# A change to a kernel

A Trainium2 kernel in raw Bass. Each change is traced through the code before it is run; then its result is given, and at the end why.

## The inputs

From the reference program:

~~~python
kernel_name = 'mk_sandwich_d2_jaxref_r8_7b5e5b'
~~~

The reference program's inputs, by name, type and shape:

~~~text
L0_attn_x: float32 [8, 256, 128]
L0_attn_w_qkv: float32 [384, 128]
L0_attn_w_out: float32 [128, 128]
L0_attn_b_out: float32 [128]
L0_attn_norm_g: float32 [1, 16, 1, 1]
L0_attn_norm_b: float32 [1, 16, 1, 1]
L0_ffn_Wqkv: float32 [6, 128, 3072]
L0_ffn_q_scale: float32 [6, 64]
L0_ffn_k_scale: float32 [6, 64]
L0_ffn_Wo: float32 [6, 1024, 128]
L0_ffn_ln_g: float32 [6, 128]
L0_ffn_ln_b: float32 [6, 128]
L0_ffn_W1: float32 [6, 128, 682]
L0_ffn_b1: float32 [6, 682]
L0_ffn_W2: float32 [6, 341, 128]
L0_ffn_b2: float32 [6, 128]
L1_attn_Wq: float32 [128, 128]
L1_attn_Wk: float32 [128, 128]
L1_attn_Wv: float32 [128, 128]
L1_attn_Wo: float32 [128, 128]
L1_attn_rel_emb: float32 [32, 16]
L1_ffn_gate_w: float32 [128, 8]
L1_ffn_gate_b: float32 [8]
L1_ffn_w1: float32 [8, 128, 512]
L1_ffn_b1: float32 [8, 512]
L1_ffn_w2: float32 [8, 512, 128]
L1_ffn_b2: float32 [8, 128]
~~~

## The kernel

This version passes the check below. Parts that the changes do not touch are left out, as marked.

~~~python
from contextlib import ExitStack
import concourse.bass as bass
from concourse import mybir
from concourse.alu_op_type import AluOpType as ALU
ACT = mybir.ActivationFunctionType
F32 = mybir.dt.float32
BF16 = mybir.dt.bfloat16
AX = mybir.AxisListType.X
P = 128
B, S, DIM, H = 8, 256, 128, 16
TOK = B * S
DEPTH = 6
ITEMS = DEPTH * B
DH = 64
PAIRS = H // 2
WIN = 32
NW = S // WIN
FF = int(DIM * 4 * 2 / 3)
# ... lines 19 to 34 left out
LN_S4 = LN_S3 + 3 * B
# ... lines 36 to 42 left out
JOBS = [job for y in range(4)
        for job in ((0, range(y, H, 4)), (1, range(y, H // 2, 4)), (1, range(H // 2 + y, H, 4)))]
NJ = len(JOBS)
LAG = 4
GATE_OPS, TAIL_OPS = 13, 6
def wait(eng, s, value):
    if not isinstance(value, int) or value > 0:
        eng.wait_ge(s, value)
def build(nc, a, out):
    ctx = ExitStack()
    with ctx:
        def sb(name, shape, dt=F32):
            return ctx.enter_context(nc.sbuf_tensor(name, shape, dt))
        def sem(name):
            return ctx.enter_context(nc.semaphore(name))
        bank = [ctx.enter_context(nc.psum_tensor(f"bank{i}", [P, 512], F32)) for i in range(3)]
        quad = ctx.enter_context(nc.psum_tensor("quad", [P, 4, 512], F32))
        sbank, obank = quad[:, 0:2, :], quad[:, 2:4, :]
        bank += [sbank[:, 0, :], sbank[:, 1, :]]
        lnbank = ctx.enter_context(nc.psum_tensor("lnbank", [P, 512], F32))
# ... lines 63 to 67 left out
        ident, onesm, blk = const("ident"), const("onesm"), const("blk")
        ident_bf = cbf[:, 0:P]
        maskv = cbf[:, P:].rearrange("p (r n) -> p r n", r=2)
        X = sb("X", [P, B, S])
        Z = sb("Z", [P, B, S])
        qk = sb("qk", [P, 16, 512])
# ... lines 74 to 96 left out
        n2m = sb("n2m", [P, H])
        qn = work[:, 1]
        t1 = work[:, 2]
        t2 = work[:, 3]
        rot = qk[:, 0:8, :]
# ... lines 102 to 108 stand in the diff
        hT = sb("hT", [P, 3, S])
        vflat = vp[:, :, :, :].rearrange("p w q n -> p (w q n)")
        qTf = qT[:, :, :].rearrange("p a t -> p (a t)")
        aoTf = aoT[:, :, :].rearrange("p a t -> p (a t)")
        kTf = kT[:, :, :].rearrange("p a t -> p (a t)")
# ... lines 114 to 120 left out
        bias = sb("bias", [P, H, S])
        sh = sb("sh", [P, 2, 512])
        px = sb("px", [P, 2, 512])
        pT = sb("pT", [P, 2, 512])
        ao = sb("ao", [P, 2, 512])
        biasf = bias[:, :, :].rearrange("p h t -> p (h t)")
        shf, pxf, pTf, aof = (t[:, :, :].rearrange("p a n -> p (a n)") for t in (sh, px, pT, ao))
        homes = ((biasf[:, 0:1024], biasf[:, 1024:2048], biasf[:, 2048:3072]),
                 (biasf[:, 3072:4096], qTf[:, 0:1024], qTf[:, 1024:2048]),
                 (shf, aoTf[:, 0:1024], aoTf[:, 1024:2048]),
# ... lines 131 to 140 left out
        mw2 = [f[:, 0:NE * EF // 2].rearrange("p (e c n) -> p e c n", e=NE // 2, c=4) for f in (kTf, tabf)]
        relv = sb("relv", [WIN, H])
        uh = sb("uh", [H, 384])
        relu_dram = nc.dram_tensor("rel_by_distance", [H, 384], F32)
        s3w = wqk[:, 0:5 * P]
# ... lines 146 to 157 stand in the diff
        mb1 = sb("mb1", [P, NE, 4])
        mb2 = sb("mb2", [P, NE, DIM])
        s4xn = (t1[:, 0, :], lnt[:, :])
        s4x = ao[:, 0, :]
        s4xt = (t1[:, 1, :], aoTf[:, 0:512])
# ... lines 163 to 166 left out
        cmp1, cmp2, cmp3 = (ge[:, i, :].rearrange("p (i n) -> p i n", i=4) for i in range(3))
        cmp4 = hT[:, 0, :].rearrange("p (i n) -> p i n", i=4)
# ... lines 169 to 179 left out
        ld_tables = sem("ld_tables")
        ld_const, ld_x, ld_s1, ld_vec = sem("ld_const"), sem("ld_x"), sem("ld_s1"), sem("ld_vec")
        ld_qk = [[sem(f"ld_{n}{half}") for half in range(2)] for n in "qk"]
        ld_v = sem("ld_v")
        ld_o, ld_w1, ld_w2 = sem("ld_o"), sem("ld_w1"), sem("ld_w2")
        ld_s3, ld_s4, ld_gate = sem("ld_s3"), sem("ld_s4"), sem("ld_gate")
        rel_in = sem("rel_in")
        stored = sem("stored")
        vp_cleared = sem("vp_cleared")
        cleared, tab_done, masks_cast = sem("cleared"), sem("tab_done"), sem("masks_cast")
        ln_mean, ln_d, ln_sq, ln_var, ln_eps, ln_rstd, ln_wide, ln_done = (
            sem("ln_" + n) for n in ("mean", "d", "sq", "var", "eps", "rstd", "wide", "done"))
        s1 = {n: sem("s1_" + n) for n in ("wt", "wts", "xt", "x", "qkv", "sb", "kv", "sb2", "g", "bd", "u", "pr", "n2",
                                          "n2m", "nr", "rn", "qg", "o", "os", "y", "ys", "x1")}
        z_ready = sem("z_ready")
        xs_ready = sem("xs_ready")
        p_full, v_full, t_full = sem("p_full"), sem("v_full"), sem("t_full")
        v_even = [sem("v_even0"), sem("v_even1")]
        v_done, t_done = sem("v_done"), sem("t_done")
        sq_done, n2_raw, n2_done, rn_done = sem("sq_done"), sem("n2_raw"), sem("n2_done"), sem("rn_done")
        parts_done, sum_done, rot_done = sem("parts_done"), sem("sum_done"), sem("rot_done")
        sc_full, po_full, hd_full, ct_full = sem("sc_full"), sem("po_full"), sem("hd_full"), sem("ct_full")
        mx_done, sh_done, px_done = sem("mx_done"), sem("sh_done"), sem("px_done")
        seeded = sem("seeded")
        pt_full, pt_done = sem("pt_full"), sem("pt_done")
        ot_full, ot_done = sem("ot_full"), sem("ot_done")
# ... lines 206 to 213 stand in the diff
        s1bank = bank + [obank[:, 0, :], obank[:, 1, :], lnbank]
        def group(stream, j):
            return stream[:, 2 * j:2 * j + 2, :].rearrange("p b t -> p (b t)")
        block = ctx.enter_context(nc.Block())
        @block.sync
        def _(sp):
# ... lines 220 to 224 left out
            for col, name in enumerate(("L0_attn_norm_g", "L0_attn_norm_b")):
# ... lines 226 to 233 left out
            def load_qk(l, kind, half):
                lo = kind * H * DH + half * 512
                sp.dma_start(wqk[:, lo:lo + 512], a["L0_ffn_Wqkv"][l, :, lo:lo + 512]).then_inc(ld_qk[kind][half], 16)
# ... lines 237 to 255 left out
            for half, t in ((0, b1a), (1, b1g)):
                for c in range(3):
                    n = P if c < 2 else FFR
                    lo = half * FF + c * P
                    sp.dma_start(t[0:n, c, :], a["L0_ffn_b1"][:, lo:lo + n].rearrange("l p -> p l"), allow_slow_non_contiguous=True).then_inc(ld_vec, 16)
            sp.wait_ge(s3["ub"], 1)
# ... lines 262 to 268 left out
            def load_xs(t, b, odd):
                if t < B:
                    sp.wait_ge(ln_done, unit1(b // 2, 2) + 1)
                else:
                    wait(sp, z_ready, t + 1)
                wait(sp, v_full, 4 * t - 4)
                sp.dma_start(xs[0:64, odd, WIN:KW], Z[0:64, b, :]).then_inc(xs_ready, 16)
                sp.dma_start(xs[64:P, odd, WIN + 1:KW], Z[64:P, b, 0:S - 1]).then_inc(xs_ready, 16)
# ... lines 277 to 342 left out
        def _(pe):
            def ln_mean_pe(src, w, u, b=lnbank):
                wait(pe, ln_done, u)
                nc.tensor.matmul(b[:, 0:w], onesm, src, start=True, stop=True).then_inc(ln_mean, 1)
            def ln_var_pe(w, u, b=lnbank):
                pe.wait_ge(ln_sq, u + 1)
                for i in range(w // P):
                    mm = nc.tensor.matmul(b[:, 2 * i:2 * i + 2], lnsq[:, i * P:i * P + P], onesm[:, 0:2], start=True, stop=True)
                mm.then_inc(ln_var, 1)
# ... lines 352 to 448 left out
            def projection(t, s, odd):
                r, half, kind = s // 4, (s // 2) % 2, s % 2
# ... lines 451 to 457 left out
                lo = kind * H * DH + half * 512
# ... lines 459 to 478 left out
            def scores(i, k):
# ... lines 480 to 482 left out
                for q in range(4):
                    for w in range(4):
                        lo = r * P + w * WIN
# ... lines 486 to 493 left out
            def turn_probs(i, k):
                pe.wait_ge(px_done, 4 * i + k + 1)
                wait(pe, ao_done, 4 * i + k)
# ... lines 497 to 499 left out
            def weigh(i, k):
# ... lines 501 to 504 left out
                wait(pe, ao_done, 4 * i + k)
                wait(pe, ot_done, 4 * i + k)
# ... lines 507 to 528 left out
            def hidden(i, c):
                if c == 0:
                    pe.wait_ge(ffn_in, i + 1)
                    pe.wait_ge(ld_w1, (i // B) * 16 + 16)
                else:
                    pe.wait_ge(h_done, 3 * i + c)
                n = P if c < 2 else FFR
                for half in range(2):
                    mm = nc.tensor.matmul(bank[2][0:n, half * S:half * S + S], w1[:, half * FF + c * P:half * FF + c * P + n],
                                          lnt[:, S:2 * S], start=True, stop=True)
                mm.then_inc(hd_full, 1)
            def contract(i):
                pe.wait_ge(h_done, 3 * i + 3)
                pe.wait_ge(ld_w2, (i // B) * 32 + 32)
                for c in range(3):
                    mm = nc.tensor.matmul(bank[2][:, 0:S], w2[:, c, :], hT[:, c, :], start=(c == 0), stop=(c == 2))
                mm.then_inc(ct_full, 1)
            def step(t, odd, p0, p1, p2, p3=True):
                i, f = t - 1, t - 2
                for s in range(8):
                    if p0:
                        projection(t, s, odd)
                    if s >= LAG and p0:
                        turn(t, s - LAG, s)
                    if s < LAG and p1:
# ... lines 554 to 561 stand in the diff
                        scores(t, 0)
                    if s in (2, 4, 6) and p1:
                        turn_out(i, s // 2 - 1)
                    if s == 0 and p2:
                        turn_out(f, 3)
                    if s % 2 == 0 and p1:
                        turn_probs(i, s // 2)
                    if s % 2 == 1 and p1:
                        weigh(i, s // 2)
                    if s in (3, 5, 7) and p0:
                        values(t, s // 2 - 1, odd)
                    if s == 1 and p1:
                        values(i, 3, 1 - odd)
                    if s == 0 and p2:
                        project_out(f)
                    if s == 1 and p2:
                        pe.wait_ge(xf_ready, f + 1)
# ... lines 579 to 584 stand in the diff
                        contract(f)
            pe.wait_ge(masks_cast, 1)
            pe.wait_ge(ln_done, LN_S2)
            nc.tensor.matmul(bank[3][:, :], ident_bf, maskv[:, 0, :], start=True, stop=True)
            nc.tensor.matmul(bank[4][:, :], ident_bf, maskv[:, 0, :], start=True, stop=True).then_inc(seeded, 1)
            step(0, 0, True, False, False, False)
# ... lines 591 to 598 left out
            def project3(b, k, u):
                wait(pe, s3["part"], 2 * b + k)
                if k == 0:
                    pe.wait_ge(ln_done, u + 2)
                if k < 2:
                    for n in range(2):
                        mm = nc.tensor.matmul(lnbank[:, n * S:n * S + S], s3w[:, (2 * k + n) * P:(2 * k + n) * P + P], s3xn,
                                              start=True, stop=True)
                else:
                    for n in range(2):
                        mm = nc.tensor.matmul(lnbank[:, n * P:n * P + P], s3xn[:, n * P:n * P + P], s3w[:, 4 * P:5 * P],
                                              start=True, stop=True)
                mm.then_inc(s3["proj"], 1)
# ... lines 612 to 618 stand in the diff
                    pe.wait_ge(z_ready, b + (ITEMS + 1))
                    wait(pe, s3["v"], b)
                    ln_mean_pe(Z[:, b, :], S, u)
                if slot in (1, 4):
                    ln_var_pe(S, u + slot // 4)
                if slot in (2, 5):
                    ln_wide_pe(S, u + slot // 5)
                if slot == 3:
                    pe.wait_ge(x2_ready, b + 1)
# ... lines 628 to 650 stand in the diff
                        rows = slice(WIN * g, WIN * g + WIN)
# ... lines 652 to 692 stand in the diff
            for slot in range(9):
                prepare(0, slot, LN_S3)
            scores3(0, 0, 0)
            step3(0, 0, True, False)
            for b in range(1, B - 2, 2):
# ... lines 698 to 705 stand in the diff
            def norm_input(g, slot):
                if g < B // 2:
                    if slot == 1:
                        ln_mean_pe(group(X, g), 512, g + LN_S4)
                    if slot == 2:
                        ln_var_pe(512, g + LN_S4)
                    if slot == 3:
                        ln_wide_pe(512, g + LN_S4)
            def up(g, e, c):
                n = 4 * e + c
                wait(pe, s4["relu"], 4 * NE * g + n - 1)
                nc.tensor.matmul(bank[2 + n % 2][:, :], mw1[:, e, c * P:c * P + P], s4xn[g % 2], start=True,
                                 stop=True).then_inc(s4["hf"], 1)
            def down(g, e):
                pe.wait_ge(s4["relu"], 4 * NE * g + 4 * e + 4)
                wait(pe, s4["ofr"], NE * g + e - 1)
# ... lines 722 to 729 left out
            for g in range(B // 2):
                pe.wait_ge(ln_done, g + (LN_S4 + 1))
# ... lines 732 to 747 left out
        def _(act):
# ... lines 749 to 753 left out
            nc.scalar.copy(w1t, bank[1][:, :]).then_inc(s1["wts"], 1)
# ... lines 755 to 758 left out
            def visit1(j, k):
                one, two = s1bank[2 * j], s1bank[2 * j + 1]
                if k == 0:
                    act.wait_ge(s1["xt"], j + 1)
                    nc.scalar.copy(group(X, j), one[:, :]).then_inc(s1["x"], 1)
                if k in NORMS1:
                    square1(j, NORMS1.index(k))
                if k == 4:
                    act.wait_ge(s1["qkv"], j + 1)
                    nc.scalar.copy(s1b[j], one[:, :])
                    nc.scalar.copy(s1kv[j][:, 0:2, :].rearrange("p i n -> p (i n)"), two[:, :]).then_inc(s1["sb"], 1)
                if k == 5:
                    act.wait_ge(s1["kv"], j + 1)
                    nc.scalar.copy(s1kv[j][:, 2:4, :].rearrange("p i n -> p (i n)"), one[:, :]).then_inc(s1["sb2"], 1)
# ... lines 773 to 775 left out
                if k == 10:
                    act.wait_ge(s1["o"], j + 1)
                    for bb in range(2):
                        last = nc.scalar.activation(s1a[j][:, bb * 256:bb * 256 + 256], one[:, bb * 256:bb * 256 + 256],
# ... lines 780 to 795 left out
            def take_turned(i, c, s):
                r, half, kind = c // 4, (c // 2) % 2, c % 2
# ... lines 798 to 801 left out
                if kind == 0:
                    last = nc.scalar.copy(qT[:, pairs, r * P:r * P + P], src)
                else:
                    lo = WIN + r * P
                    last = nc.scalar.copy(kT[:, pairs, lo:lo + P], src)
                last.then_inc(t_done, 1)
            def exps(i, k):
                act.wait_ge(sh_done, 4 * i + k + 1)
                wait(act, pt_full, 4 * i + k - 1)
                nc.scalar.activation(px[:, k % 2, :], sh[:, k % 2, :], ACT.Exp).then_inc(px_done, 1)
            def take_probs(i, k):
                act.wait_ge(pt_full, 4 * i + k + 1)
                wait(act, o_full, 4 * i + k - 1)
                nc.scalar.copy(pT[:, k % 2, :], obank[:, 0, :]).then_inc(pt_done, 1)
            def take_out(i, k):
                r, g = k // 2, k % 2
                act.wait_ge(ot_full, 4 * i + k + 1)
                if k == 0:
                    wait(act, po_full, i)
                nc.scalar.copy(aoT[:, 4 * g:4 * g + 4, r * P:r * P + P],
                               obank[:, 1, :].rearrange("p (a n) -> p a n", a=4)).then_inc(ot_done, 1)
            def gelu(i, c):
                n = P if c < 2 else FFR
                act.wait_ge(hd_full, 3 * i + c + 1)
                nc.scalar.activation(ge[0:n, c, :], bank[2][0:n, S:2 * S], ACT.Gelu,
                                     bias=b1g[0:n, c, bass.ds(i // B, 1)]).then_inc(ge_done, 1)
            def step(t, odd, p0, p1, p2, p3=True):
                i, f = t - 1, t - 2
                for s in range(8):
# ... lines 831 to 844 left out
                    if s == 1 and p2:
                        act.wait_ge(z1_done, f + 1)
                        nc.scalar.copy(xf[0:64, :], Z[0:64, f % B, :])
                        nc.scalar.copy(xf[64:P, 1:S], Z[64:P, f % B, 0:S - 1]).then_inc(xf_ready, 1)
# ... lines 849 to 871 left out
            def prepare(b, odd, slot, u):
                if slot in (0, 3):
                    ln_sq_act(S, u + slot // 3)
                if slot == 8:
                    act.wait_ge(s3["proj"], 3 * b + 3)
                    wait(act, s3["pv"], NJ * b - NJ)
# ... lines 878 to 917 stand in the diff
            step3(0, 0, True, False)
            for b in range(1, B - 2, 2):
# ... lines 920 to 926 stand in the diff
                if g < B // 2:
                    wait(act, s4["xt"], g)
                    nc.scalar.copy(s4x, group(X, g)).then_inc(s4["xc"], 1)
            def squares_out(g):
                act.wait_ge(s4["t"], TAIL_OPS * g + 3)
                nc.scalar.activation(ysq, yc, ACT.Square).then_inc(s4["ysq"], 1)
            act.wait_ge(x3_ready, B)
            ln_sq_act(512, LN_S4)
            token_sources(0)
            for g in range(B // 2):
# ... lines 937 to 939 left out
                nc.scalar.copy(s4xt[g % 2], bank[1][:, :]).then_inc(s4["xts"], 1)
                act.wait_ge(s4["d"], GATE_OPS * g + 3)
                nc.scalar.activation(pe_[:, :, :], lh[:, :, :], ACT.Exp).then_inc(s4["ex"], 1)
                for n in range(4 * NE):
                    act.wait_ge(s4["hf"], 4 * NE * g + n + 1)
                    nc.scalar.activation(h1[:, (n // 4) % 2, n % 4, :], bank[2 + n % 2][:, :], ACT.Relu,
                                         bias=mb1[:, n // 4, n % 4:n % 4 + 1]).then_inc(s4["relu"], 1)
# ... lines 947 to 952 left out
        def _(dve):
            tt, red = nc.vector.tensor_tensor, nc.vector.tensor_reduce
            def ln_d_dve(src, w, u, b=lnbank):
                dve.wait_ge(ln_mean, u + 1)
                tt(lnd[:, 0:w], src, b[:, 0:w], ALU.subtract).then_inc(ln_d, 1)
            def ln_eps_dve(w, u, b=lnbank):
                dve.wait_ge(ln_var, u + 1)
                nc.vector.tensor_scalar(lnv[:, 0:w // P], b[:, 0:2 * (w // P)].rearrange("p (i o) -> p i o", o=2)[:, :, 0],
                                        1e-5, None, ALU.add).then_inc(ln_eps, 1)
            def ln_out_dve(dst, w, u, b=lnbank):
                dve.wait_ge(ln_wide, u + 1)
                tt(dst, lnd[:, 0:w], b[:, 0:w], ALU.mult).then_inc(ln_done, 1)
# ... lines 965 to 975 left out
            tt(uh[:, :], bank[2][0:H, 0:384], const("neg")[0:H, :], ALU.add).then_inc(s3["ub"], 1)
# ... lines 977 to 979 left out
            def eps1(j, n, b):
                dve.wait_ge(ln_var, unit1(j, n) + 1)
                nc.vector.tensor_scalar(s1lnv[:, j, :], b[:, 0:8].rearrange("p (i o) -> p i o", o=2)[:, :, 0],
                                        1e-5, None, ALU.add).then_inc(ln_eps, 1)
            def out1(dst, j, n, b):
                dve.wait_ge(ln_wide, unit1(j, n) + 1)
                tt(dst, s1c[j], b[:, :], ALU.mult).then_inc(ln_done, 1)
# ... lines 987 to 1027 left out
            def tables(k):
                scale = scales[:, k, :, :]
                tt(tab[:, :, 2 * k, :, :], rotc[:, 2 * k].unsqueeze(1).broadcast_to([P, DEPTH, 2, DH]),
                   scale.unsqueeze(2).broadcast_to([P, DEPTH, 2, DH]), ALU.mult)
                for lo, other in ((0, DH // 2), (DH // 2, 0)):
                    last = tt(tab[:, :, 2 * k + 1, :, lo:lo + DH // 2],
# ... lines 1034 to 1051 left out
            def heads(ap):
                return ap.rearrange("p (h d) -> p h d", d=DH)
            def parts(t, c):
                r, kind = c // 4, c % 2
                dve.wait_ge(sq_done, 8 * t + c + 1)
                wait(dve, t_full, 8 * t + c - 7)
                wait(dve, sum_done, 4 * t + c // 2 - 1)
                both = slice(c, swapped_of(c) + 1, swapped_of(c) - c)
                table = tab[:, bass.ds(t // B, 1), 2 * kind:2 * kind + 2, r, :].rearrange("p l o d -> p o l d")
                tt(qk[:, both, :].rearrange("p o (h d) -> p o h d", d=DH),
                   heads(bank[c % 2][:, :]).unsqueeze(1).broadcast_to([P, 2, PAIRS, DH]),
                   table.broadcast_to([P, 2, PAIRS, DH]), ALU.mult).then_inc(parts_done, 1)
            def norms(t, m):
                lo = square_of(2 * m)
                wait(dve, rn_done, 4 * t + m - 1)
                red(n2[:, m % 2, :], qk[:, lo:lo + 2, :].rearrange("p a (h d) -> p (a h) d", d=DH), AX, ALU.add).then_inc(n2_raw, 1)
            def by_pair(ap):
                return ap.rearrange("p (q o n) -> p o q n", o=2, n=DH)
            def shift_scores(i, k):
# ... lines 1071 to 1073 left out
                red(m, sc, AX, ALU.max).then_inc(mx_done, 1)
                dve.wait_ge(mx_done, 4 * i + k + 1)
                wait(dve, px_done, 4 * i + k - 1)
                tt(by_pair(sh[:, k % 2, :]), sc, m.unsqueeze(3).broadcast_to([P, 2, 4, DH]), ALU.subtract).then_inc(sh_done, 1)
# ... lines 1078 to 1083 left out
            def divide_out(i, k):
# ... lines 1085 to 1088 left out
                nc.vector.reciprocal(r, o[:, :, :, DH]).then_inc(rd_done, 1)
                dve.wait_ge(rd_done, 4 * i + k + 1)
                wait(dve, ot_full, 4 * i + k - 1)
                tt(by_pair(ao[:, b, :]), o[:, :, :, 0:DH], r.unsqueeze(3).broadcast_to([P, 2, 4, DH]),
                   ALU.mult).then_inc(ao_done, 1)
            def add_attention(i):
                dve.wait_ge(po_full, i + 1)
                z = Z[:, i % B, :]
                tt(z, z, bank[2][:, 0:S], ALU.add).then_inc(z1_done, 1)
            def scale_norm(i):
                l = bass.ds(i // B, 1)
                ln_out_dve(lnt[:, 0:S], S, LN_S2 + i, bank[2])
                dve.wait_ge(ln_done, i + (LN_S2 + 1))
                nc.vector.tensor_scalar(lnt[:, S:2 * S], lnt[:, 0:S], lng[:, l], lnb[:, l], ALU.mult, ALU.add).then_inc(ffn_in, 1)
            def gate(i, c):
# ... lines 1104 to 1106 left out
                nc.vector.scalar_tensor_tensor(out=hT[0:n, c, :], in0=bank[2][0:n, 0:S], scalar=b1a[0:n, c, l],
                                               in1=ge[0:n, c, :], op0=ALU.add, op1=ALU.mult).then_inc(h_done, 1)
            def add_feed_forward(i):
                dve.wait_ge(ct_full, i + 1)
                z = Z[:, i % B, :]
                nc.vector.scalar_tensor_tensor(out=z, in0=bank[2][:, 0:S], scalar=b2c[:, bass.ds(i // B, 1)], in1=z, op0=ALU.add,
                                               op1=ALU.add).then_inc(z_ready, 1)
            def step(t, odd, p0, p1, p2, p3=True):
                i, f = t - 1, t - 2
                for s in range(8):
                    if s == 0 and p3:
                        add_feed_forward(t - 3)
                    if s == 1 and p2:
                        add_attention(f)
                    if s == 3 and p2:
                        ln_eps_dve(S, LN_S2 + f, bank[2])
                    if s == 2 and p2:
                        ln_d_dve(xf[:, :], S, LN_S2 + f, bank[2])
                    if s == 7 and p2:
# ... lines 1126 to 1137 stand in the diff
                        seed(t, 0)
                    if s % 2 == 1 and p0:
                        norms(t, s // 2)
                    if s == 5 and p2:
                        gate(f, 0)
                    if s % 2 == 1 and p1:
# ... lines 1144 to 1154 left out
            def prepare(b, odd, slot, u):
# ... lines 1156 to 1160 left out
                if slot == 2:
                    ln_out_dve(lnt[:, 0:S], S, u)
                    dve.wait_ge(ln_done, u + 1)
                    tt(x, x, lnt[:, 0:S], ALU.add).then_inc(x2_ready, 1)
                if slot == 3:
                    dve.wait_ge(x2_ready, b + 1)
                    ln_d_dve(x, S, u + 1)
                if slot == 5:
                    wait(dve, s3["v"], b)
                    ln_out_dve(s3xn, S, u + 1)
                if slot in (6, 7):
                    n = slot - 6
                    dve.wait_ge(s3["proj"], 3 * b + n + 1)
                    tt(s3part[:, n, :], lnbank[:, :], const("rope")[:, 512 * n:512 * n + 512], ALU.mult).then_inc(s3["part"], 1)
                    dve.wait_ge(s3["part"], 2 * b + n + 1)
                    if n == 0:
                        wait(dve, s3["qm"], b)
# ... lines 1178 to 1220 stand in the diff
            step3(0, 0, True, False)
            for b in range(1, B - 2, 2):
# ... lines 1223 to 1229 stand in the diff
            def norm_input(g, slot):
                if g < B // 2:
                    if slot == 0:
                        ln_d_dve(group(X, g), 512, g + LN_S4)
                    if slot == 1:
                        ln_eps_dve(512, g + LN_S4)
                    if slot == 2:
                        ln_out_dve(s4xn[g % 2], 512, g + LN_S4)
# ... lines 1238 to 1283 left out
            def result(g):
# ... lines 1285 to 1288 left out
                tt(outs, yn, s4xt[g % 2], ALU.add).then_inc(s4["out"], 1)
# ... lines 1290 to 1314 left out
        def _(pool):
# ... lines 1316 to 1318 left out
            def rotate(t, m):
                pair = rot[:, 2 * m:2 * m + 2, :]
                lo = swapped_of(2 * m)
# ... lines 1322 to 1360 left out
            for k in (0, 2):
# ... lines 1362 to 1364 left out
                last = nc.gpsimd.tensor_copy(dst[:, :, 1, :], src[:, :, 0, :])
            last.then_inc(s3["w"], 1)
            def mask_q(b, odd):
                pool.wait_ge(s3["qk"], 2 * b + 1)
                wait(pool, s3["full"], 4 * b - 4)
                for r in range(2):
                    back = s3q.rearrange("p (r t) -> p r t", r=2)[:, r, ::-1]
                    last = tt(qm[:, odd, :, r * P:r * P + P], back.unsqueeze(1).broadcast_to([P, 4, P]),
# ... lines 1373 to 1406 left out
def constants():
# ... lines 1408 to 1416 left out
    half = np.arange(0, DH, 2, dtype=f)
# ... lines 1418 to 1423 left out
    scale = base[None, :] ** power[:, None]
    scale = np.concatenate([scale, scale], -1).astype(f)
# ... lines 1426 to 1450 left out
    hidden = np.where((key > q) | (key < q - WIN), -1e30, 0.0)
# ... lines 1452 to 1455 left out
    first[0:WIN] = np.tile(own_first(np.where(key < 0, -1e30, hidden)), (1, PAIRS))
# ... lines 1457 to 1477 left out
~~~

## The check

Each version is built for the chip and then run in the instruction-level simulator with its race detector on. The run must end, and the outputs must be finite and agree with the reference within bounds. A version can fail by a data race, a semaphore race, a deadlock, NaN or inf, wrong values, a read of memory that it has not written, or a refusal by the build. The simulator fills memory that was never written with NaN and refuses most reads of bytes that still belong to an earlier tile.

## Change 1, to the kernel above

~~~diff
--- before.py
+++ after.py
@@ -102,7 +102,7 @@
         qT = sb("qT", [P, PAIRS, S])
         kT = sb("kT", [P, PAIRS, KW])
         vp = sb("vp", [P, NW, PAIRS, VB])
-        mx = sb("mx", [P, 2, PAIRS])
+        mx = sb("mx", [P, 3, PAIRS])
         rd = sb("rd", [P, 2, PAIRS])
         aoT = sb("aoT", [P, PAIRS, S])
         ge = sb("ge", [P, 3, S])
@@ -146,12 +146,15 @@
         s3wo = wv[:, 0:4 * P].rearrange("p (g n) -> p g n", g=4)
         s3xn = t1[:, 0, 0:S]
         s3part = qn
-        dn, rdn = (sb(n, [P, 2, 4]) for n in ("dn", "rdn"))
+        dn, rdn = (sb(n, [P, 2, 2, 2, 4]) for n in ("dn", "rdn"))
         s3q, s3k = t1[:, 1, 0:S], (t1[:, 1, S:2 * S], t1[:, 0, S:2 * S])
         qm = rotf[:, 0:8 * S].rearrange("p (o y t) -> p o y t", o=2, y=4)
         vs = qTf[:, 0:4 * H * WIN].rearrange("p (o i h n) -> p o i h n", o=2, i=2, h=H)
         s3ot = aoTf[:, 0:4 * S].rearrange("p (y t) -> p y t", y=4)
         s3y = aoTf[:, 4 * S:5 * S]
+        s3px = (px[:, 0, :], px[:, 1, :], ao[:, 0, :])
+        s3sh = (sh[:, 0, :], sh[:, 1, :], ao[:, 1, :])
+        s3raw = [t.rearrange("p c t -> p (c t)")[:, 0:2 * S] for t in (ge[:, :, :], hT[:, :, :])]
         mw1 = vflat[:, 0:NE * EF].rearrange("p (e f) -> p e f", e=NE)
         gw = sb("gw", [P, NE])
         gb = sb("gb", [P, NE])
@@ -206,8 +209,8 @@
         o_full, rd_done, ao_done = sem("o_full"), sem("rd_done"), sem("ao_done")
         z1_done, xf_ready, ffn_in = sem("z1_done"), sem("xf_ready"), sem("ffn_in")
         ge_done, h_done = sem("ge_done"), sem("h_done")
-        s3 = {n: sem("s3_" + n) for n in ("w", "proj", "part", "qk", "qm", "v", "full", "add", "mx", "px", "pn", "rdn",
-                                          "ptf", "pts", "pv", "ot", "y", "ys", "u", "ub")}
+        s3 = {n: sem("s3_" + n) for n in ("w", "proj", "part", "qk", "qm", "v", "full", "mx", "px", "rdn", "raw",
+                                          "rdw", "ptf", "pts", "pv", "ot", "y", "ys", "u", "ub")}
         x2_ready, x3_ready = sem("x2_ready"), sem("x3_ready")
         s4 = {n: sem("s4_" + n) for n in ("gate", "xc", "xt", "xts", "d", "ex", "hf", "relu", "of", "ofr", "om", "acc",
                                           "ysq", "t", "rs", "out")}
@@ -554,8 +557,8 @@
                         turn(i, s + 8 - LAG, s, not p0)
                     if s == 4 and p2:
                         ln_wide_pe(S, LN_S2 + f, bank[2])
-                    if s in (5, 6) and p2:
-                        hidden(f, s - 5)
+                    if s == 6 and p2:
+                        hidden(f, 1)
                     if s in (0, 2, 4) and p1:
                         scores(i, s // 2 + 1)
                     if s == 6 and p0:
@@ -579,6 +582,8 @@
                         ln_mean_pe(xf[:, :], S, LN_S2 + f, bank[2])
                     if s == 2 and p2:
                         ln_var_pe(S, LN_S2 + f, bank[2])
+                    if s == 5 and p2:
+                        hidden(f, 0)
                     if s == 6 and p2:
                         hidden(f, 2)
                     if s == 7 and p2:
@@ -612,7 +617,7 @@
             def out3(b):
                 pe.wait_ge(s3["ot"], 2 * b + 2)
                 for g in range(4):
-                    mm = nc.tensor.matmul(lnbank[:, 0:S], s3wo[:, g, :], s3ot[:, g, :], start=(g == 0), stop=(g == 3))
+                    mm = nc.tensor.matmul(lnbank[:, S:2 * S], s3wo[:, g, :], s3ot[:, g, :], start=(g == 0), stop=(g == 3))
                 mm.then_inc(s3["y"], 1)
             def prepare(b, slot, u):
                 if slot == 0:
@@ -628,23 +633,24 @@
                     ln_mean_pe(X[:, b, :], S, u + 1)
                 if slot in (6, 7, 8):
                     project3(b, slot - 6, u)
-            def finish(b, slot, u, after_v):
-                if slot == 9:
-                    pe.wait_ge(s3["v"], b + 3 if after_v else B)
+            def finish(b, slot, u):
+                if slot == 8:
+                    wait(pe, s3["part"], min(2 * b + 4, 2 * B))
                     pe.wait_ge(ln_done, u)
                     out3(b)
+                if slot == 9:
+                    pe.wait_ge(s3["ys"], b + 1)
+                    wait(pe, s3["v"], min(b + 2, B))
+                    ln_mean_pe(s3y, S, u)
                 if slot == 10:
-                    pe.wait_ge(s3["ys"], b + 1)
-                    ln_mean_pe(s3y, S, u)
+                    ln_var_pe(S, u)
                 if slot == 11:
-                    ln_var_pe(S, u)
-                if slot == 12:
                     ln_wide_pe(S, u)
             def scores3(b, odd, y):
                 if y == 0:
                     pe.wait_ge(s3["qk"], 2 * b + 2)
                     pe.wait_ge(s3["qm"], b + 1)
-                wait(pe, s3["add"], NJ * b + 3 * y)
+                wait(pe, s3["mx"], NJ * b + 3 * y)
                 for r in range(2):
                     w = P * (r + 1)
                     for g in range(4):
@@ -652,41 +658,59 @@
                         mm = nc.tensor.matmul(quad[:, g, P * r:P * r + w], qm[rows, odd, y, r * P:r * P + P],
                                               s3k[odd][rows, 0:w], start=True, stop=True)
                 mm.then_inc(s3["full"], 1)
-            def attend(b, odd, m):
-                if 2 <= m <= NJ + 1:
-                    n = m - 2
-                    pe.wait_ge(s3["pn"], NJ * b + n + 1)
-                    wait(pe, s3["pts"], NJ * b + n)
-                    for q in range(4):
-                        mm = nc.tensor.transpose(bank[2][:, q * P:q * P + P], px[:, n % 2, q * P:q * P + P], ident)
-                    mm.then_inc(s3["ptf"], 1)
-                if m >= 3:
-                    n = m - 3
-                    r, heads = JOBS[n]
-                    y = n // 3
-                    pe.wait_ge(s3["pts"], NJ * b + n + 1)
-                    if n == 0:
-                        pe.wait_ge(s3["v"], b + 1)
-                    if n in (0, 6):
-                        wait(pe, s3["ot"], 2 * b - 1 + n // 6)
-                    lo = (y % 2) * S + r * P
-                    for kb in range(r + 1):
-                        for x, h in enumerate(heads):
-                            row, q = WIN * (h // 4), x * (r + 1) + kb
-                            mm = nc.tensor.matmul(bank[y // 2][row:row + WIN, lo:lo + P], vs[:, odd, kb, h, :],
-                                                  pT[:, n % 2, q * P:q * P + P], start=(kb == 0), stop=(kb == r))
-                    mm.then_inc(s3["pv"], 1)
+            def turn3(n):
+                pe.wait_ge(s3["px"], n + 1)
+                wait(pe, s3["pts"], n)
+                for q in range(4):
+                    mm = nc.tensor.transpose(bank[2][:, q * P:q * P + P], s3px[n % 3][:, q * P:q * P + P], ident)
+                mm.then_inc(s3["ptf"], 1)
+            def weigh3(n):
+                b, m = n // NJ, n % NJ
+                r, heads = JOBS[m]
+                y = m // 3
+                pe.wait_ge(s3["pts"], n + 1)
+                if m == 0:
+                    pe.wait_ge(s3["v"], b + 1)
+                if m in (0, 6):
+                    wait(pe, s3["ot"], 2 * b - 1 + m // 6)
+                lo = (y % 2) * S + r * P
+                for kb in range(r + 1):
+                    for x, h in enumerate(heads):
+                        row, q = WIN * (h // 4), x * (r + 1) + kb
+                        mm = nc.tensor.matmul(bank[y // 2][row:row + WIN, lo:lo + P], vs[:, b % 2, kb, h, :],
+                                              pT[:, n % 2, q * P:q * P + P], start=(kb == 0), stop=(kb == r))
+                mm.then_inc(s3["pv"], 1)
+            def spread_inverses(b, half):
+                pe.wait_ge(s3["rdn"], 2 * b + half + 1)
+                pe.wait_ge(s3["raw"], 2 * b + half + 1)
+                for y in range(2):
+                    for r in range(2):
+                        lo = y * S + r * P
+                        for g in range(4):
+                            mm = nc.tensor.matmul(bank[half][WIN * g:WIN * g + WIN, lo:lo + P],
+                                                  rdn[:, half, y, r, g:g + 1].broadcast_to([P, WIN]), ident, start=True, stop=True)
+                mm.then_inc(s3["rdw"], 1)
             def step3(b, odd, next_batch, batch_before):
                 u = 3 * b + (LN_S3 + 1)
-                for m in range(NJ + 3):
-                    attend(b, odd, m)
+                for m in range(NJ if next_batch else NJ + 4):
+                    n = NJ * b + m
+                    if 2 <= n <= NJ * B + 1:
+                        turn3(n - 2)
+                    if 3 <= n <= NJ * B + 2:
+                        weigh3(n - 3)
                     if next_batch:
                         prepare(b + 1, m, u if batch_before else LN_S3 + 2)
                     if batch_before:
-                        finish(b - 1, m, u + 2 if next_batch else u, next_batch)
+                        finish(b - 1, m, u + 2 if next_batch else u)
+                    if m == 3 and batch_before:
+                        spread_inverses(b - 1, 1)
+                    if m == 9:
+                        spread_inverses(b, 0)
+                    if m == 15:
+                        spread_inverses(b, 1)
                     if m in (2, 5, 8):
                         scores3(b, odd, m // 3 + 1)
-                    if m == NJ + 2 and next_batch:
+                    if m == NJ - 1 and next_batch:
                         scores3(b + 1, 1 - odd, 0)
             pe.wait_ge(ld_s3, 16 * 7)
             pe.wait_ge(s3["w"], 1)
@@ -698,8 +722,8 @@
                 step3(b, 1, True, True)
                 step3(b + 1, 0, True, True)
             step3(B - 1, 1, False, True)
-            for slot in range(9, 13):
-                finish(B - 1, slot, LN_S4 - 1, False)
+            for slot in range(8, 12):
+                finish(B - 1, slot, LN_S4 - 1)
             pe.wait_ge(ld_gate, 64)
             pe.wait_ge(ld_s4, 16 * (NE + 1))
             pe.wait_ge(x3_ready, B)
@@ -878,40 +902,50 @@
                     nc.scalar.copy(vs[:, odd, :, :, 0:HD], lnbank[:, 0:2 * P].rearrange("p (i h d) -> p i h d", i=2, h=H))\
                         .then_inc(s3["v"], 1)
             def finish(b, slot, u):
+                if slot == 8:
+                    act.wait_ge(s3["y"], b + 1)
+                    nc.scalar.copy(s3y, lnbank[:, S:2 * S]).then_inc(s3["ys"], 1)
                 if slot == 9:
-                    act.wait_ge(s3["y"], b + 1)
-                    nc.scalar.copy(s3y, lnbank[:, 0:S]).then_inc(s3["ys"], 1)
-                if slot == 10:
                     ln_sq_act(S, u)
-            def attend(b, m):
-                if 2 <= m <= NJ + 1:
-                    act.wait_ge(s3["ptf"], NJ * b + m - 1)
-                    wait(act, s3["pv"], NJ * b + m - 3)
-                    nc.scalar.copy(pT[:, m % 2, :], bank[2][:, :]).then_inc(s3["pts"], 1)
-                if m < NJ:
-                    r, heads = JOBS[m]
-                    w = P * (r + 1)
-                    act.wait_ge(s3["mx"], NJ * b + m + 1)
-                    wait(act, s3["ptf"], NJ * b + m - 1)
-                    for n in range(len(heads)):
-                        last = nc.scalar.activation(px[:, m % 2, n * w:n * w + w], sh[:, m % 2, n * w:n * w + w], ACT.Exp,
-                                                    bias=mx[:, m % 2, n:n + 1], accum_out=dn[:, m % 2, n:n + 1])
-                    last.then_inc(s3["px"], 1)
-            def take_out3(b, odd, n):
-                act.wait_ge(s3["pv"], NJ * b + 6 * n + 6)
-                wait(act, s3["y"], b)
-                nc.scalar.copy(aoTf[:, 512 * n:512 * n + 512].rearrange("p (c t) -> p c t", c=4),
-                               bank[n][:, :].rearrange("p (c t) -> p c t", c=4)[:, :, ::-1]).then_inc(s3["ot"], 1)
+            def take_turned3(n):
+                act.wait_ge(s3["ptf"], n + 1)
+                wait(act, s3["pv"], n - 1)
+                nc.scalar.copy(pT[:, n % 2, :], bank[2][:, :]).then_inc(s3["pts"], 1)
+            def exps3(b, m):
+                n = NJ * b + m
+                r, heads = JOBS[m]
+                w = P * (r + 1)
+                act.wait_ge(s3["mx"], n + 1)
+                wait(act, s3["ptf"], n - 2)
+                if m in (0, 6):
+                    wait(act, s3["rdn"], 2 * b - 1 + m // 6)
+                for x, h in enumerate(heads):
+                    g = h // 4
+                    last = nc.scalar.activation(s3px[n % 3][:, x * w:x * w + w], s3sh[n % 3][:, x * w:x * w + w], ACT.Exp,
+                                                bias=mx[:, n % 3, x:x + 1], scale=-1.0,
+                                                accum_out=dn[:, m // 6, (m // 3) % 2, r, g:g + 1])
+                last.then_inc(s3["px"], 1)
+            def take_raw(b, half):
+                act.wait_ge(s3["pv"], NJ * b + 6 * half + 6)
+                wait(act, s3["ot"], 2 * b - 1 + half)
+                nc.scalar.copy(s3raw[half].rearrange("p (c t) -> p c t", c=4),
+                               bank[half][:, :].rearrange("p (c t) -> p c t", c=4)[:, :, ::-1]).then_inc(s3["raw"], 1)
             def step3(b, odd, next_batch, batch_before):
                 u = 3 * b + (LN_S3 + 1)
-                for m in range(NJ + 3):
-                    attend(b, m)
+                for m in range(NJ if next_batch else NJ + 3):
+                    n = NJ * b + m
                     if next_batch:
                         prepare(b + 1, 1 - odd, m, u if batch_before else LN_S3 + 2)
                     if batch_before:
                         finish(b - 1, m, u + 2 if next_batch else u)
-                    if m in (10, 14):
-                        take_out3(b, odd, m // 14)
+                    if m < NJ:
+                        exps3(b, m)
+                    if 2 <= n <= NJ * B + 1:
+                        take_turned3(n - 2)
+                    if m == 2 and batch_before:
+                        take_raw(b - 1, 1)
+                    if m in (8, 14):
+                        take_raw(b, m // 14)
             act.wait_ge(s3["w"], 1)
             for slot in range(9):
                 prepare(0, 0, slot, LN_S3)
@@ -920,7 +954,7 @@
                 step3(b, 1, True, True)
                 step3(b + 1, 0, True, True)
             step3(B - 1, 1, False, True)
-            for slot in range(9, 13):
+            for slot in range(8, 12):
                 finish(B - 1, slot, LN_S4 - 1)
             act.wait_ge(ld_gate, 64)
             def token_sources(g):
@@ -1126,12 +1160,13 @@
                         gate(f, 2)
                     if p0:
                         parts(t, s)
-                    if s == 4 and p2:
-                        scale_norm(f)
                     if s == 6 and p2:
                         gate(f, 1)
                     if s in (0, 2, 4) and p1:
                         shift_scores(i, s // 2 + 1)
+                    if s == 4 and p2:
+                        scale_norm(f)
+                    if s in (0, 2, 4) and p1:
                         seed(i, s // 2 + 1)
                     if s == 6 and p0:
                         shift_scores(t, 0)
@@ -1178,43 +1213,53 @@
                     tt((s3q, s3k[odd])[n], s3part[:, n, 0:S], s3part[:, n, S:2 * S], ALU.add).then_inc(s3["qk"], 1)
             def finish(b, slot, u):
                 x = X[:, b, :]
+                if slot == 9:
+                    ln_d_dve(s3y, S, u)
                 if slot == 10:
-                    ln_d_dve(s3y, S, u)
+                    ln_eps_dve(S, u)
                 if slot == 11:
-                    ln_eps_dve(S, u)
-                if slot == 12:
                     ln_out_dve(lnt[:, 0:S], S, u)
                     dve.wait_ge(ln_done, u + 1)
                     tt(x, x, lnt[:, 0:S], ALU.add).then_inc(x3_ready, 1)
-            def attend(b, m):
-                r, hs = JOBS[m]
+            def shift3(b, m):
+                n = NJ * b + m
+                r, heads = JOBS[m]
                 w = P * (r + 1)
                 dve.wait_ge(s3["full"], 4 * b + m // 3 + 1)
-                wait(dve, s3["px"], NJ * b + m - 1)
-                part = sh[:, m % 2, :].rearrange("p (h n) -> p h n", n=w)
-                groups = (slice(0, 4), slice(0, 2), slice(2, 4))[m % 3]
-                tt(part, quad[:, groups, P * r:P * r + w], bias[:, hs[0]:hs[-1] + 1:4, S - w:S], ALU.add).then_inc(s3["add"], 1)
-                dve.wait_ge(s3["add"], NJ * b + m + 1)
-                red(mx[:, m % 2, 0:len(hs)], part, AX, ALU.max, negate=True).then_inc(s3["mx"], 1)
-            def normalise3(b, m):
-                r, hs = JOBS[m]
-                n = len(hs)
-                dve.wait_ge(s3["px"], NJ * b + m + 1)
-                nc.vector.reciprocal(rdn[:, m % 2, 0:n], dn[:, m % 2, 0:n]).then_inc(s3["rdn"], 1)
-                dve.wait_ge(s3["rdn"], NJ * b + m + 1)
-                part = px[:, m % 2, :].rearrange("p (h n) -> p h n", h=n)
-                tt(part, part, rdn[:, m % 2, 0:n].unsqueeze(2).broadcast_to([P, n, P * (r + 1)]), ALU.mult).then_inc(s3["pn"], 1)
+                wait(dve, s3["px"], n - 2)
+                for x, h in enumerate(heads):
+                    last = nc.vector.tensor_tensor_reduce(out=s3sh[n % 3][:, x * w:x * w + w], in0=quad[:, h // 4, P * r:P * r + w],
+                                                          in1=bias[:, h, S - w:S], scale=-1.0, scalar=3e38, op0=ALU.add,
+                                                          op1=ALU.min, accum_out=mx[:, n % 3, x:x + 1])
+                last.then_inc(s3["mx"], 1)
+            def invert(b, half):
+                dve.wait_ge(s3["px"], NJ * b + 6 * half + 6)
+                wait(dve, s3["rdw"], 2 * b - 1 + half)
+                flat = [t[:, half].rearrange("p y r g -> p (y r g)") for t in (rdn, dn)]
+                nc.vector.reciprocal(flat[0], flat[1]).then_inc(s3["rdn"], 1)
+            def divide3(b, half):
+                dve.wait_ge(s3["rdw"], 2 * b + half + 1)
+                wait(dve, s3["y"], b)
+                tt(aoTf[:, 512 * half:512 * half + 512].rearrange("p (c t) -> p c t", c=4),
+                   s3raw[half].rearrange("p (c t) -> p c t", c=4),
+                   bank[half][:, :].rearrange("p (c t) -> p c t", c=4)[:, :, ::-1], ALU.mult).then_inc(s3["ot"], 1)
             def step3(b, odd, next_batch, batch_before):
                 u = 3 * b + (LN_S3 + 1)
-                for m in range(NJ + 3):
+                for m in range(NJ if next_batch else NJ + 4):
                     if m < NJ:
-                        attend(b, m)
-                    if 1 <= m <= NJ:
-                        normalise3(b, m - 1)
+                        shift3(b, m)
+                    if m == 2 and batch_before:
+                        invert(b - 1, 1)
+                    if m in (8, 14):
+                        invert(b, m // 14)
                     if next_batch:
                         prepare(b + 1, 1 - odd, m, u if batch_before else LN_S3 + 2)
                     if batch_before:
                         finish(b - 1, m, u + 2 if next_batch else u)
+                    if m == 3 and batch_before:
+                        divide3(b - 1, 1)
+                    if m in (9, 15):
+                        divide3(b, m // 15)
             dve.wait_ge(rel_in, 16)
             for slot in range(9):
                 prepare(0, 0, slot, LN_S3)
@@ -1223,7 +1268,7 @@
                 step3(b, 1, True, True)
                 step3(b + 1, 0, True, True)
             step3(B - 1, 1, False, True)
-            for slot in range(9, 13):
+            for slot in range(8, 12):
                 finish(B - 1, slot, LN_S4 - 1)
             dve.wait_ge(ld_gate, 64)
             dve.wait_ge(x3_ready, B)
~~~

### Trace

1. Hunks in order.
- `mx` grows to three slots.
- `dn`, `rdn` become [P,2,2,2,4]. New views: `s3px` (px0, px1, ao0), `s3sh` (sh0, sh1, ao1), `s3raw` (first 512 columns of `ge`, `hT`).
- `s3` loses "add", "pn" and gains "raw", "rdw".
- PE stage 2: `hidden(f, 0)` moves to the end of s=5.
- `out3` writes `lnbank[:, S:2*S]`.
- PE `finish` moves to slots 8–11 with new waits; `scores3` waits on "mx".
- PE `attend` becomes `turn3`, `weigh3`, `spread_inverses` (bank 0/1); `step3` runs 12 slots, 16 for the last batch.
- ACT `finish` moves to slots 8, 9; new `take_turned3`, `exps3`, `take_raw`.
- DVE stage 2: `scale_norm` moves behind `shift_scores` at s=4.
- DVE `finish` moves to slots 9–11; new `shift3`, `invert`, `divide3`.
- Tail loops become `range(8, 12)`.

2. Stage 2 reorder. `hidden(f,0)` waits `ffn_in >= i+1`, raised by `scale_norm` at DVE s=4, which waits on `ln_wide` from PE s=4. PE issues `ln_wide_pe` and then `scores(i,3)` at s=4, so the `shift_scores` now in front of `scale_norm` is fed before PE reaches s=5. `gate(f,0)` at DVE s=5 follows `norms`, which needs `sq_done` only. The bodies of `seed` and the remaining PE waits are left out. No cycle shows in the printed lines.

3. `quad` reuse. `scores3(b,y)` waits `mx >= 12b+3y`: all jobs of earlier y are done. "mx" is raised once per `shift3`, on the last reduce. `shift3` waits `full >= 4b+m//3+1`. For b=0, m=2, PE waits for mx≥3; DVE jobs 0–2 need full≥1 and px≥0. Closed in both directions.

4. Three-slot rings. `shift3(n)` overwrites `s3sh[n%3]` and `mx[:, n%3]`, last read by `exps3(n-3)`, which raises px to n-2: `wait(dve, s3["px"], n - 2)`. `exps3(n)` overwrites `s3px[n%3]`, read by `turn3(n-3)`: `ptf >= n-2` matches. `turn3(n)` waits `pts >= n` for bank 2. `take_turned3(n)` waits `pv >= n-1` for `pT[n%2]`. The last trips are n=97 for `turn3(95)` and n=98 for `weigh3(95)`, both inside the guards. The sign works out: sh = -(s+bias), mx = min = -max, and Exp with scale -1 and bias mx gives exp(s+bias-max).

5. `dn` and `rdn`. Jobs 0–5 cover y=0,1, r=0 (g 0–3) and r=1 (g 0–1, 2–3), so all 16 entries of a half are written before `invert` (`px >= 12b+6half+6`). `exps3` at m=6 waits `rdn >= 2b`, raised by `invert(b-1,1)` at DVE m=2: correct. At m=0 it waits `rdn >= 2b-1`, raised by `invert(b-1,0)`. `invert` waits `rdw >= 2b-1+half`, the earlier spread of the same half. The reduce builder and the step-0 stationary operand `broadcast_to([P, WIN])` are new; the Trainium skill does not say whether either is refused.

6. Banks 0/1. The chain is `weigh3` → pv → `take_raw` → raw → `spread_inverses` → rdw → `divide3` → ot → next `weigh3` (m=0 waits 2b-1, m=6 waits 2b). `weigh3(12b)` issues at PE m=3 and needs `divide3(b-1,0)` from DVE m=9 of the step before, which is available. `weigh3` of job 6 issues at m=9 and needs `divide3(b-1,1)` at DVE m=3. `spread(b-1,1)` at PE m=3 needs raw≥2b (ACT m=2, pv≥12b from PE m=2) and rdn≥2b (DVE m=2). Both raw and spread are read reversed per 128 columns, so the query orders agree.

7. `lnbank` in slots 7–9 of `step3(b)`, writing c for the batch in the step. PE slot 8 runs `project3(c+1,2)` into columns 0:256 and then `out3(c-1)` into 256:512. `out3` waits `part >= 2(c-1)+4 = 2c+2`. Batch c+1 raises part to 2c+3 and 2c+4, so this wait alone is weak. However, `project3(c+1,2)` just before it waits `part >= 2(c+1)+2`, which covers the DVE read at slot 7. Closed by the neighbour.

8. Can ACT read `lnbank` while `out3` writes it? ACT slot 8 `prepare` has `act.wait_ge(s3["proj"], 3 * b + 3)` and then copies `lnbank[:, 0:2*P]` to `vs`. "proj" fires at the end of `project3`, and `out3` follows directly with four matmuls into `lnbank[:, S:2*S]`, the same 2 KiB bank, all partitions. `out3` waits on ot, `ln_done` and part, and not on "v": the removed line `pe.wait_ge(s3["v"], b + 3 if after_v else B)` was that guard. On the ACT side, the copy also waits `pv >= NJ*b - NJ`, which is 12c and met at PE m=2. ACT program order puts it after `take_turned3(n-3)` from m=7, which PE raised at m=7. Nothing orders the copy after `s3["y"]`. For c=1, `project3(2,2)` raises proj to 9, and ACT's copy and `out3(0)` are both free. The bytes are disjoint, but the Trainium skill, "PSUM — Partial Sum Buffer", states that a TensorE write and a ScalarE read in one bank and quadrant collide even at disjoint columns. One line (877) of ACT `prepare` is the last before the diff and is printed; no further wait is there. This is a bank conflict on the printed lines.

9. Slot 9. `finish(b,9)` waits `v >= min(b+2, B)` and then writes `lnbank[:, 0:S]`. With b=c-1 that is c+1, while the copy for batch c+1 raises v to c+2, so the count is one short. The preceding `ys >= b+1` comes from the ACT instruction issued after the `vs` copy. The Trainium skill, "PSUM — Partial Sum Buffer", gives ScalarE a strict FIFO queue, so in practice the copy precedes it. `ys` also covers the read of 256:512. This wait is weak but closed by `ys`.

10. Norm counters. In the step, prepare uses u, u+1 (slots 0–5) and finish uses u+2 (9–11). `out3` waits `ln_done >= u+2`, raised at DVE slot 5. In the last step, finish(6) uses u=LN_S3+22, and the tail uses LN_S4-1=LN_S3+23, so they are consistent. In the tail, `out3(7)` waits ot≥16 from `divide3(7,1)` at m=15, and `ln_done >= u` keeps it behind `ln_out_dve` of batch 6. `divide3(c,0)` waits y≥c before overwriting `aoTf`. `divide3(c-1,1)` waits y≥c-1, met in the step before.

11. Deadlock check near slot 8–9. ACT m=8 runs finish (y from PE m=8), `exps3(8)`, then `take_raw(c,0)`, which needs pv≥12c+6 from PE m=8. `out3(c-1)` needs ot≥2c from DVE m=3. DVE m=9 `ln_d` needs PE m=9, which needs `ys` and is not blocked. `shift3(c,9)` needs `scores3` at the end of PE m=8, which waits mx≥12c+9 from DVE m=8. No cycle.

12. Weighing. Counts, values and rings close. The unguarded place is step 8: from `step3(1)` on, ACT's `vs` copy from `lnbank` and `out3`'s writes into the other half of that bank have no ordering, and they start together. If the detector tracks only bytes, this passes. A build refusal of the new operands is possible but not shown. The forecast is a PSUM bank conflict.

Verdict before the run: it fails with a data race (chance of passing: 30 in 100).

### Result

The version failed with a data race.

~~~text
PsumBankConflict: PSUM bank conflict (core 0): Activation READ(lnbank) and the earlier PE WRITE(lnbank) both use PSUM bank 7, partitions 0-31, and nothing orders them: the earlier instruction is PE instruction #17679 and engine Activation is only synchronized with PE instructions through #17675.
Prior Instruction I-23101 :  PE Matmult out=[dt.float32@lnbank_set+256:[[512, 128], [1, 256]]] in=[dt.float32@aoT_set+768:[[2048, 128], [1, 256]], dt.float32@wv_set+384:[[1024, 128], [1, 128]]] start_tensor_calc=False stop_tensor_calc=True tile_size=(128, 128) tile_position=(0, 0)  update:S[s3_y]++1
Current Instruction I-30835 : ACT TensorCopy wait:S[s3_pv]>=12 out=[dt.float32@qT_set:[[2048, 128], [32, 32], [1, 8]]] in=[dt.float32@lnbank_set:[[512, 128], [1, 256]]]  update:S[s3_v]++1
~~~

## Why change 1 failed

Another version passed the same check. Against the failing version:

~~~diff
--- before.py
+++ after.py
@@ -934,10 +934,10 @@
                 u = 3 * b + (LN_S3 + 1)
                 for m in range(NJ if next_batch else NJ + 3):
                     n = NJ * b + m
+                    if batch_before:
+                        finish(b - 1, m, u + 2 if next_batch else u)
                     if next_batch:
                         prepare(b + 1, 1 - odd, m, u if batch_before else LN_S3 + 2)
-                    if batch_before:
-                        finish(b - 1, m, u + 2 if next_batch else u)
                     if m < NJ:
                         exps3(b, m)
                     if 2 <= n <= NJ * B + 1:
~~~

The message pairs a PE write and an ACT read in `lnbank`. I-23101 is the last matmul of `out3` (offset 256, `update:S[s3_y]++1`), and I-30835 is the `vs` copy from columns 0:256. Its wait `s3_pv>=12` equals `NJ * b - NJ` for b=2, so this is slot 8 of `step3(1)`. PE runs `project3(2,2)`, raising "proj" to 9, then the four matmuls of `out3(0)`: #17675 likely raises "proj", and #17679 is four instructions later. The copy waits only on "proj" and "pv". The rule, from the message and from the Trainium skill, "PSUM — Partial Sum Buffer": two engines in one bank and quadrant must be ordered even at disjoint columns. In the original kernel `pe.wait_ge(s3["v"], b + 3 if after_v else B)` held `out3` behind an ACT copy, and the change removed it.

The repair moves ACT's `finish` ahead of `prepare`. `act.wait_ge(s3["y"], b + 1)` then precedes the `vs` copy, which orders it after `out3`: a cure for this pair. The swap also puts the `vs` copy after the instruction raising "ys", so "ys" no longer covers the slot-9 write, and `min(b + 2, B)` stays one short. The write is still held by "pts": in slot 9 of `step3(1)`, `turn3(19)` and `weigh3(18)` come before PE's `finish` and wait for "pts" at 19, which `take_turned3(18)` raises after the `vs` copy in ACT's slot 8; that version passed in the simulator only. By the same page an overlap on a chip raises `PSUM_COLLISION` and can return wrong data to the reader.

The trace in hindsight. Step 8 decided it, naming the pair, the bank, proj at 9 and pv at 12c. The result settles two doubts. For two engines' accesses to PSUM, the detector goes by bank and quadrant, not by bytes alone (step 12). The build accepted `tensor_tensor_reduce` and the broadcast stationary operand (step 5). Step 2 is false in "needs `sq_done` only": `norms` waits on `rn_done`, and the `sq_done` wait stands in `parts`. Step 2 also rested on left-out bodies and waits. The short "v" count noted in step 9 also stands in the passing version, where the reorder removes the cover by "ys" that the step relied on; the "pts" waits at the head of PE's slot 9, which the step did not mention, still order that write after the `vs` copy.

To carry over. When a matmul group moves into the free half of a PSUM bank, or into an earlier slot with a wait removed, list every other engine's access to that bank and check that a semaphore orders each pair. Disjoint columns do not order them.
